# A change to a kernel

A Trainium2 kernel in raw Bass. Each change is traced through the code before it is run; then its result is given, and at the end why.

## The inputs

From the reference program:

~~~python
kernel_name = 'mk_xattn_ffn_d4_seqx_r8_4d8c52'
~~~

The reference program's inputs, by name, type and shape:

~~~text
x: float32 [2, 256, 128]
ctx_1024: float32 [2, 512, 128]
fside_BxS2_0: float32 [2, 512]
L0_xattn_w_out: float32 [128, 128]
L0_xattn_b_out: float32 [128]
L0_ffn_Wg: float32 [128, 8]
L0_ffn_alpha: float32 [8]
L0_ffn_ln_w: float32 [8, 128]
L0_ffn_ln_b: float32 [8, 128]
L0_ffn_fc1_w: float32 [8, 128, 512]
L0_ffn_fc1_b: float32 [8, 512]
L0_ffn_fc2_w: float32 [8, 512, 128]
L0_ffn_fc2_b: float32 [8, 128]
L1_xattn_Wq: float32 [128, 128]
L1_xattn_bq: float32 [128]
L1_xattn_Wk: float32 [128, 128]
L1_xattn_bk: float32 [128]
L1_xattn_Wv: float32 [128, 128]
L1_xattn_bv: float32 [128]
L1_xattn_Wo: float32 [128, 128]
L1_xattn_bo: float32 [128]
L1_ffn_index_b: int32 [256]
L1_ffn_index_t: int32 [256]
L1_ffn_sw1: float32 [64, 128]
L1_ffn_sb1: float32 [64]
L1_ffn_sw2: float32 [64, 128]
L1_ffn_sb2: float32 [64]
L1_ffn_sw3: float32 [128, 64]
L1_ffn_sb3: float32 [128]
L1_ffn_s_ln_g: float32 [64]
L1_ffn_s_ln_b: float32 [64]
L1_ffn_sg_w: float32 [1, 128]
L1_ffn_sg_b: float32 [1]
L1_ffn_eg_w: float32 [8, 128]
L1_ffn_eg_b: float32 [8]
L1_ffn_exp_bias: float32 [8]
L1_ffn_ew1: float32 [8, 64, 128]
L1_ffn_eb1: float32 [8, 64]
L1_ffn_ew2: float32 [8, 64, 128]
L1_ffn_eb2: float32 [8, 64]
L1_ffn_ew3: float32 [8, 128, 64]
L1_ffn_eb3: float32 [8, 128]
L1_ffn_sel_ln_g: float32 [64]
L1_ffn_sel_ln_b: float32 [64]
L2_xattn_Wq: float32 [128, 128]
L2_xattn_Wk: float32 [128, 128]
L2_xattn_Wv: float32 [128, 128]
L2_ffn_clip_x: float32 [1]
L2_ffn_clip_down: float32 [1]
L2_ffn_w_gate: float32 [352, 128]
L2_ffn_w_up: float32 [352, 128]
L2_ffn_w_down: float32 [128, 352]
L3_xattn_Wq: float32 [128, 16, 64]
L3_xattn_bq: float32 [16, 64]
L3_xattn_Wk: float32 [128, 16, 64]
L3_xattn_bk: float32 [16, 64]
L3_xattn_Wv: float32 [128, 16, 64]
L3_xattn_bv: float32 [16, 64]
L3_xattn_Wo: float32 [16, 64, 128]
L3_xattn_bo: float32 [128]
L3_ffn_ln1_w: float32 [128]
L3_ffn_ln2_w: float32 [128]
L3_ffn_wqkv: float32 [192, 128]
L3_ffn_wo: float32 [128, 128]
L3_ffn_gate_w: float32 [8, 128]
L3_ffn_w13: float32 [8, 512, 128]
L3_ffn_w2: float32 [8, 128, 256]
~~~

## The kernel

This version passes the check below. Parts that the changes do not touch are left out, as marked.

~~~python
from contextlib import ExitStack
import numpy as np
import concourse.bass as bass
from concourse import mybir
F32 = mybir.dt.float32
BF16 = mybir.dt.bfloat16
I32 = mybir.dt.int32
U32 = mybir.dt.uint32
ALU = mybir.AluOpType
ACT = mybir.ActivationFunctionType
AX_X = mybir.AxisListType.X
ABSMAX = bass.bass_isa.ReduceOp.absmax
P = 128
NT = 4
T = NT * P
B = 2
SQ = T // B
SK = 512
NK = B * SK
KT = NK // P
H = 16
HD = 8
NPART = 3
PAD = 96
MROW = PAD + 4 * NPART
PROWS = NPART * HD
MAXR = 4 * NPART
ROWS_A = MAXR + NPART * PROWS
VW = 32
G = 8
E = 8
F0 = 512
H1 = 64
NU = E + 1
I2 = 352
I2R = I2 - 2 * P
DH3 = 64
KV3 = 4
F3 = 256
EPS = 1e-5
# ... lines 41 to 47 stand in the diff
            clip=2, bv3=1024)
W_A = dict(wo0=P, wg0=E)
W_B = dict(wq1=P, wk1=P, wv1=P, wo1=P)
W_C = dict(w12=NU * P, w3=5 * P)
W_D = dict(wg1=NU, wq2=P, wk2=P, wv2=P, wqkv=192, wo3f=P,
           gate3=E, wo3=8 * P)
def columns(widths):
    at, out = 0, {}
    for name, width in widths.items():
        out[name] = (at, at + width)
        at += width
    return out, at
def mega_kernel(nc, d, out_dram):
    ctx = ExitStack()
    with ctx:
# ... lines 63 to 70 left out
        const_t, C = pack("const_t", CONST)
# ... lines 72 to 76 left out
        Kst = sb("Kst", [P, B, H, SK], BF16)
        Qst = sb("Qst", [P, B, H, SQ], BF16)
        REP = sb("REP", [P, 4 * H * PAD], BF16)
        REPv = REP[:, :].rearrange("p (t h r) -> p t h r", t=4, h=H)
        VX = sb("VX", [P, 8192])
        Vaug = VX[:, 0:4096].rearrange("p (k h w) -> p k h w", k=KT, h=H)
# ... lines 83 to 86 left out
        Kparts = REP[:, 0:NPART * NK].rearrange("p (i k) -> p i k", i=NPART)
        Qparts = REP[:, NPART * NK:NPART * (NK + T)].rearrange("p (i t) -> p i t", i=NPART)
        V3 = Kst[:, :, :, :].rearrange("p b h k -> p (b h k)").bitcast(F32).rearrange("p (k n) -> p k n", k=KT)
# ... lines 90 to 110 left out
        WD2 = dict(gate2=w2_t[:, 0:3 * P], up2=w2_t[:, 3 * P:6 * P], down2=w2_t[:, 6 * P:])
# ... lines 112 to 137 left out
        parts = sb("parts", [P, NPART, 640], BF16)
        Kscr = nc.dram_tensor("k_rows", (B, PROWS, H, SK), BF16).ap()
        Qscr = nc.dram_tensor("q_rows", (B, PROWS + 2 * HD, H, SQ), BF16).ap()
# ... lines 141 to 143 left out
        identb = sb("identb", [P, P], BF16)
        maskb = sb("maskb", [P, 2, P], BF16)
        onesel = sb("onesel", [P, 4, P], BF16)
# ... lines 147 to 153 left out
        mp = sb("mp", [P, 2, 2, NPART, 4], BF16)
# ... lines 155 to 159 left out
        bq3s = sb("bq3s", [P, 8])
        lg = sb("lg", [P, NT, NU])
        v8 = sb("v8", [P, NT, E])
        i8 = sb("i8", [P, NT, E], U32)
        i8f = sb("i8f", [P, NT, E])
        gt = sb("gt", [P, NT, 8])
        oh = sb("oh", [P, 2, NT, E])
        comb = sb("comb", [P, NT, NU])
        combT = sb("combT", [NU, T])
        b9s = sb("b9s", [NU, P])
        tmask = sb("tmask", [P, NT])
        qs = sb("qs", [P, 48])
        ps = ctx.enter_context(nc.psum_tensor("ps", [P, 8, 512], F32))
        def bank(b, n=1):
# ... lines 174 to 180 stand in the diff
            k_loaded00 k_loaded01 k_loaded02 k_loaded03 q_loaded00 q_loaded01 q_loaded02 q_loaded03 k_loaded10 k_loaded11 k_loaded12 k_loaded13 q_loaded10 q_loaded11 q_loaded12 q_loaded13
            parts_ready rep_dve rep_act rep_pool rep_turned stack_dve stack_act
            var_ready rstd_ready xn_ready xn_turned lnT_ready
            smax_ready smax_read m_ready m_turned mrow_ready st_ready p_ready pv_ready ot_ready
            ot_turned o_ready onat_turned onatT_ready proj_ready x_ready
            k1_ready v1_ready v1_read logit_ready comb_ready comb_turned combT_ready hd_ready
            h_ready act_ready y_ready y_added gate_exp gate_diff
            u_ready hh_ready silu_ready c_ready sq_ready var1_ready std1_ready z_ready z_turned zT_dve zT_act
            b9_ready b9_read
            kv2_ready kv2_read q2_ready q2_read s2_ready nm2_ready p2_ready p2_turned pt2_ready
            wscale_ready wq_ready wq_turned wq_read ax_ready ax_all scales_ready clip_exp xq_ready xq_turned
            xqT_ready g2_ready sg_ready hq_ready y2_ready y2_read y2_turned
            k3_ready k3_act v3_ready v3_act v3_biased q3_ready q3_out bq3_ready
            s3_ready nm3_ready p3_ready scaled3_ready t3_ready pt3_ready pv3_ready o3_ready
            qkv_ready
            stored""".split()
        S = {n: sem(n) for n in names}
# ... lines 198 to 200 left out
        for t in range(NT):
            tiles += [("4", t, KV3), ("r", t, H)]
# ... lines 203 to 221 left out
        def stack_copy(eng, n, tl, h0, nh):
            kind, t, _ = tiles[tl]
            src = bankb(lot_bank(n))[0:PAD, 0:nh * P].rearrange("p (h t) -> p h t", h=nh)
            to = K4[0:PAD, h0:h0 + nh, t * P:(t + 1) * P] if kind == "4" else \
                Qst[0:PAD, t // 2, h0:h0 + nh, (t % 2) * P:(t % 2 + 1) * P]
            return eng.tensor_copy(to, src) if eng is nc.vector else eng.copy(to, src)
        def spread(eng, n):
# ... lines 229 to 231 left out
            eng.wait_ge(s.parts_ready, NPART * (n // 4) + j + 1)
# ... lines 233 to 236 left out
            src = parts[:, j, at:at + heads * HD].rearrange("p (h o c) -> p h o c", h=heads, o=1)\
                .to_broadcast([P, heads, 3, HD])
            i = eng.copy(to, src) if eng is nc.scalar else eng.tensor_copy(to, src)
            i.then_inc(done, 1)
        def spread_and_stack(eng, to_spread, to_stack):
            odd, done = (1, s.stack_act) if eng is nc.scalar else (0, s.stack_dve)
            def stack_lots(tile):
                for n, (tl, h0, nh) in enumerate(lots):
                    if tl == tile and n % 2 == odd:
                        eng.wait_ge(s.rep_turned, n + 1)
                        stack_copy(eng, n, tl, h0, nh).then_inc(done, 1)
# ... lines 248 to 255 left out
        SCALES = [float(P) ** -0.5, float(HD) ** -0.5, float(HD) ** -0.5]
        PAIRS3 = H // 2 * 2 * B
# ... lines 258 to 264 left out
        def pair3(n):
            g, c, qt = n // 4, n // 2 % 2, n % 2
            b, h0 = group_heads(2, g)
            return g, c, qt, h0 // 2 + c, b
        def group_heads(a, g):
            return g // 4, 4 * (g % 4)
        def add_expert(dve, e, count, b0, y_base=0):
            dve.wait_ge(s.y_ready, y_base + e + 1)
            if count:
                dve.wait_ge(s.y_added, count)
            y = bank(b0 + e % 2).rearrange("p (t n) -> p t n", t=NT)
            for t in range(NT):
                i = dve.scalar_tensor_tensor(out=x[:, t, :], in0=y[:, t, :], scalar=comb[:, t, e:e + 1],
                                             in1=x[:, t, :], op0=ALU.mult, op1=ALU.add)
            i.then_inc(s.y_added, 1)
        @block.sync
        def _(sp):
            def store_keys(phase, b):
                for i in range(NPART):
# ... lines 284 to 292 stand in the diff
            def store_queries(phase, b):
                for i in range(NPART):
                    sp.wait_ge(s.q_split, NPART * (2 * phase + b) + i + 1)
# ... lines 296 to 304 stand in the diff
                            .then_inc(S[f"q_loaded{b}{q}"], 16)
            sp.dma_start(x[:, :, :], d["x"]).then_inc(s.ld_x, 16)
# ... lines 307 to 319 stand in the diff
            store_queries(0, 1)
            load_keys(0, 1)
            load_queries(0, 1)
            sp.dma_start(rows_t[:, :], d["rows"]).then_inc(s.ld_rows, 16)
            sp.dma_start(wa_t[:, :], d["w_a"]).then_inc(s.ld_wa, 16)
            sp.dma_start(cols_t[:, :], d["cols"]).then_inc(s.ld_cols, 16)
            sp.dma_start(wb_t[:, :], d["w_b"]).then_inc(s.ld_wb, 16)
            sp.dma_start(fc1, d["fc1"]).then_inc(s.ld_fc1, 16)
            sp.dma_start(fc2, d["fc2"]).then_inc(s.ld_fc2, 16)
            sp.dma_start(w12, d["w12"]).then_inc(s.ld_w12, 16)
            sp.dma_start(w3s, d["w3s"]).then_inc(s.ld_w3s, 16)
            sp.dma_start(b12, d["b12"]).then_inc(s.ld_b12, 16)
            sp.dma_start(wd_t[:, :], d["w_d"]).then_inc(s.ld_wd, 16)
            sp.wait_ge(s.pv_ready, G)
            sp.dma_start(idx, d["idx"]).then_inc(s.ld_idx, 16)
            sp.wait_ge(s.st_ready, UNIT[1])
            for b in range(B):
                for q in range(4):
                    sp.dma_start(Qst[0:MAXR, b, 4 * q:4 * q + 4, :], d["zeros"]).then_inc(s.ld_zero, 16)
            for b in range(B):
                store_keys(1, b)
                load_keys(1, b)
            sp.wait_ge(s.y_ready, E + 1)
            sp.dma_start(w2_t, d["w_2"]).then_inc(s.ld_w2, 16)
            for b in range(B):
                store_queries(1, b)
                load_queries(1, b)
            sp.dma_start(W3, d["w3"]).then_inc(s.ld_w3, 16)
            sp.wait_ge(s.pv3_ready, G)
            sp.dma_start(w13, d["w13"]).then_inc(s.ld_w13, 16)
            sp.dma_start(w2e, d["w2e"]).then_inc(s.ld_w2e, 16)
            sp.wait_ge(s.y_added, 2 * E)
            sp.dma_start(out_dram, x[:, :, :]).then_inc(s.stored, 16)
            sp.wait_ge(s.stored, 16)
        @block.gpsimd
        def _(pool):
# ... lines 356 to 360 left out
            pool.memset(Qst[0:MAXR, :, :, :].rearrange("p b h t -> p (b h t)").bitcast(F32), 0.0)\
                .then_inc(s.rows_zero, 1)
            pool.memset(nhalf[:, :], -0.5).then_inc(s.setup_pool, 1)
            pool.memset(Vaug[:, :, :, HD:HD + 1], 1.0).then_inc(s.setup_pool, 1)
# ... lines 365 to 371 left out
            pool.wait_ge(s.ld_const, 16)
            pool.tensor_copy(identb[:, :], C["ident"]).then_inc(s.masks_ready, 1)
            pool.tensor_copy(maskb[:, 0, :], C["mask_n"]).then_inc(s.masks_ready, 1)
            pool.tensor_copy(maskb[:, 1, :], C["mask_t"]).then_inc(s.masks_ready, 1)
            pool.wait_ge(s.ld_ctx, 16)
            pool.tensor_copy(Vaug[:, :, :, 0:HD], CTXN.rearrange("p k (h c) -> p k h c", h=H))\
# ... lines 378 to 419 left out
        def _(act):
            def ln_out(k):
# ... lines 422 to 426 left out
                else:
                    act.copy(dst[:, :], bank(0)).then_inc(s.lnT_ready, 1)
            def attention(a):
                scale = SCALES[a]
                for step in range(G + 5):
                    g = step - 2
                    n_units = (UNIT[a + 1] - UNIT[a]) // G
                    for part in range(2):
# ... lines 435 to 444 left out
                        if part == 0 and 0 <= step - 1 < G:
# ... lines 446 to 448 left out
                            b, h0 = group_heads(a, gg)
                            act.copy(Qst[MROW0[a]:MROW0[a] + MAXR, b, h0:h0 + 4, :],
                                     bankb(2)[0:MAXR, 0:SQ].unsqueeze(1).to_broadcast([MAXR, 4, SQ]))\
                               .then_inc(s.mrow_ready, 1)
                    if 0 <= step - 3 < G:
# ... lines 454 to 457 left out
                        act.copy(OT[:, (m % 2) * SQ:(m % 2 + 1) * SQ], bank(7)[:, (m % 2) * SQ:(m % 2 + 1) * SQ])\
# ... lines 459 to 465 left out
            def attention3():
                for n in range(PAIRS3 + LAG):
                    m = n - LAG
                    for half in range(2):
                        if m >= 0:
# ... lines 471 to 476 left out
                            act.copy(to[:, :, qt * P:(qt + 1) * P],
                                     bank(T_BANKS[half]).rearrange("p (k q) -> p k q", k=4))\
                                .then_inc(s.pt3_ready, 1)
                        if n < PAIRS3:
                            i = 2 * n + half
                            act.wait_ge(s.nm3_ready, i + 1)
                            if n >= 4:
                                act.wait_ge(s.t3_ready, 2 * (n - 4) + half + 1)
                            act.activation(P3[:, i % 8, :], bank(S_BANKS[n % 2][half]), ACT.Exp,
                                           bias=nm3[:, i % 8:i % 8 + 1],
                                           accum_out=sum3[:, i % 16:i % 16 + 1]).then_inc(s.p3_ready, 1)
                    if n < 6:
                        queries3(n + 2)
            def onat_out(n):
                act.wait_ge(s.onat_turned, n + 1)
# ... lines 492 to 497 stand in the diff
            act.wait_ge(s.ld_cols, 16)
            ln_out(1)
            ln_out(2)
            act.wait_ge(s.gate_diff, 1)
            act.activation(gt[:, :, 1], gt[:, :, 0], ACT.Exp).then_inc(s.gate_exp, 1)
            for e in range(E):
                for c in range(4):
                    n = 4 * e + c
                    act.wait_ge(s.h_ready, n + 1)
                    if e >= 2:
                        act.wait_ge(s.y_ready, e - 1)
                    act.activation(actT[:, e % 2, c, :], bank(c), ACT.Gelu_apprx_tanh,
                                   bias=CB["fc1_b"][:, n:n + 1]).then_inc(s.act_ready, 1)
            ln_out(3)
# ... lines 512 to 523 left out
            def values3(n0, n1):
                for n in range(n0, n1):
                    k, half = n // 2, n % 2
                    act.wait_ge(s.v3_ready, n + 1)
                    act.copy(V3[:, k, half * 512:(half + 1) * 512], bank(v3_bank(n))).then_inc(s.v3_act, 1)
# ... lines 529 to 538 left out
            for n in range(4):
# ... lines 540 to 542 left out
                act.copy(to, bank(6 + n % 2)).then_inc(s.kv2_read, 1)
# ... lines 544 to 554 left out
            act.wait_ge(s.ld_rows, 16)
# ... lines 556 to 560 left out
            for t in range(NT):
                act.wait_ge(s.p2_turned, t + 1)
                act.copy(PT2[:, t, :, :].rearrange("p k q -> p (k q)"), bank(4 + t))\
# ... lines 564 to 566 left out
            for n in range(3):
                act.wait_ge(s.wq_turned, n + 1)
                if n < 2:
                    i = act.copy(wgT[:, n, :, :].rearrange("p c n -> p (c n)"), bankb(1 + n)[:, 0:3 * P])
                else:
                    act.copy(wdT[:, 0:2, :].rearrange("p c n -> p (c n)"), bankb(3)[:, 0:2 * P])
                    i = act.copy(wdT[0:I2R, 2, :], bankb(3)[0:I2R, 2 * P:3 * P])
# ... lines 574 to 576 left out
            act.copy(xqT[:, :], bankb(0)[:, 0:T]).then_inc(s.xqT_ready, 1)
# ... lines 578 to 607 left out
        def _(dve):
# ... lines 609 to 687 left out
            def attention(a):
                n_banks = (MAXB[a + 1] - MAXB[a]) // G
                for step in range(G + 4):
                    for part in range(8):
# ... lines 692 to 695 left out
                        if 0 <= g < G:
                            o = bank(2)[:, 256:512].rearrange("p (t c w) -> p t c w", t=2, c=4)
                            b, h0 = group_heads(a, g)
                            to = Onat[:, 2 * b:2 * b + 2, HD * h0:HD * h0 + 4 * HD].rearrange(
                                "p t (c w) -> p t c w", c=4)
                            if part == 2:
                                dve.wait_ge(s.ot_turned, groups(a, g) + 1)
                                mark = marked(dve.reciprocal(rden[:, :, :].unsqueeze(3), o[:, :, :, HD:HD + 1]))
                            elif part == 3:
                                dve.wait_ge(s.dve_done, mark)
                                dve.tensor_tensor(to, o[:, :, :, 0:HD],
                                                  rden[:, :, :].unsqueeze(3).to_broadcast([P, 2, 4, HD]),
# ... lines 708 to 755 left out
            def add_row(row):
                link(dve.tensor_tensor(x[:, :, :], x[:, :, :],
                                       row.unsqueeze(1).to_broadcast([P, NT, P]), ALU.add))
            def one_hots(n_hot):
                link(dve.tensor_copy(i8f[:, :, :], i8[:, :, :]))
                for j in range(n_hot):
                    i = dve.tensor_tensor(oh[:, j, :, :], C["eidx"].unsqueeze(1).to_broadcast([P, NT, E]),
                                          i8f[:, :, j:j + 1].to_broadcast([P, NT, E]), ALU.is_equal)
# ... lines 764 to 771 left out
            def mix(j0, j1):
                for j, w in ((0, j0), (1, j1)):
                    i = dve.tensor_tensor(oh[:, j, :, :], oh[:, j, :, :],
                                          gt[:, :, w:w + 1].to_broadcast([P, NT, E]), ALU.mult)
# ... lines 776 to 779 left out
            dve.wait_ge(s.ld_x, 16)
            variances(0)
            dve.wait_ge(s.ld_ctxT, 16)
            split_rows(Kparts[:, :, 0:SK], ctxT[:, 0:SK], rest[:, 0:SK], None, 'k_split')
            normalised(0)
            for b in range(B):
                if b:
                    dve.wait_ge(s.ld_ctxT1, 16)
                    split_rows(Kparts[:, :, SK:NK], ctxT[:, SK:NK], rest[:, 0:SK], None, 'k_split')
                dve.wait_ge(s.xn_turned, 1)
                split_rows(Qparts[:, :, b * SQ:(b + 1) * SQ], bank(7 * b)[:, 0:SQ], rest[:, 0:SQ], None,
                           'q_split')
            add_row(C["bo0"])
# ... lines 793 to 797 left out
            dve.wait_ge(s.ld_cols, 16)
# ... lines 799 to 816 left out
            signal(dve.tensor_tensor(comb[:, :, 0:E], comb[:, :, 0:E],
                                   RB["alpha"].unsqueeze(1).to_broadcast([P, NT, E]), ALU.mult), 'comb_ready')
            def indexed_tokens():
                dve.wait_ge(s.ld_idx, 16)
                link(dve.tensor_copy(idf[:, 0:2, :], idx[:, :, :]))
                for j, n in ((0, B), (1, SQ)):
# ... lines 823 to 825 left out
                for b in range(B):
                    i = dve.tensor_scalar(idf[:, 2 + b, :], idf[:, 0, :], float(b), None, ALU.is_equal)
                link(i)
                for t in range(NT):
                    i = dve.scalar_tensor_tensor(out=eqm[:, t, :], in0=idf[:, 1, :],
                                                 scalar=C["tokpos"][:, t % 2:t % 2 + 1],
# ... lines 832 to 834 left out
            def keys1(b):
                dve.wait_ge(s.k1_ready, b + 1)
                dve.wait_ge(S[f"k_stored{b}"], 16 * NPART)
                split_rows(Kparts[:, :, b * SK:(b + 1) * SK], bank(6), rest[:, 0:SK], CB["bk1"], 'k_split')
            def values1(b):
                dve.wait_ge(s.v1_ready, b + 1)
                dve.tensor_tensor(Vaug[:, 4 * b:4 * b + 4, :, 0:HD],
                                  bank(6).rearrange("p (k h c) -> p k h c", k=4, h=H),
                                  RB["bv1"].rearrange("p (h c) -> p h c", h=H).unsqueeze(1).to_broadcast([P, 4, H, HD]),
# ... lines 844 to 865 left out
            for b in range(B):
                dve.wait_ge(S[f"q_stored{b}"], 16 * (NPART + 2))
                split_rows(Qparts[:, :, b * SQ:(b + 1) * SQ], bank(2)[:, b * SQ:(b + 1) * SQ], rest[:, 0:SQ],
# ... lines 869 to 883 left out
            signal(dve.tensor_tensor(lg[:, :, :], bank(7)[:, 0:NT * NU].rearrange("p (t e) -> p t e", t=NT),
                                   RB["gb"].unsqueeze(1).to_broadcast([P, NT, NU]), ALU.add), 'gate_diff')
# ... lines 886 to 894 left out
            link(dve.tensor_tensor(comb[:, :, 0:E], lg[:, :, 0:E],
                                   RB["ebias"].unsqueeze(1).to_broadcast([P, NT, E]), ALU.add))
# ... lines 897 to 910 left out
            signal(dve.tensor_tensor(comb[:, :, 0:E], oh[:, 0, :, :],
                                   gt[:, :, 1:2].to_broadcast([P, NT, E]), ALU.mult), 'comb_ready')
# ... lines 913 to 926 left out
            for t in range(NT):
                i = dve.tensor_tensor(U[:, t, 0:NU, :], U[:, t, 0:NU, :],
                                      m9[:, t, :].unsqueeze(2).to_broadcast([P, NU, H1]), ALU.subtract)
# ... lines 930 to 946 left out
            for t in range(NT):
                i = dve.tensor_tensor(U[:, t, 0:NU, :], U[:, t, 0:NU, :],
                                      r9[:, t, :].unsqueeze(2).to_broadcast([P, NU, H1]), ALU.mult)
# ... lines 950 to 1030 left out
            dve.memset(V4[:, :, :, HD:HD + 1], 1.0)
            cos4 = C["cos"].rearrange("p (t c) -> p t c", t=NT)
            sin4 = C["sin"].rearrange("p (t c) -> p t c", t=NT)
            for pair in range(2):
                dve.wait_ge(s.qkv_ready, pair + 1)
                src = bank(1 + pair)[:, 0:384].rearrange("p (t n) -> p t n", t=2)
                for j in range(2):
                    t = 2 * pair + j
                    v = src[:, j, 0:160].rearrange("p (h c) -> p h c", c=HD)
                    a1 = qrope[:, t, :].rearrange("p (h c) -> p h c", c=HD)
                    a2 = qrot[:, t, :].rearrange("p (h c) -> p h c", c=HD)
                    cb = cos4[:, t, :].unsqueeze(1).to_broadcast([P, 20, HD])
                    sb_ = sin4[:, t, :].unsqueeze(1).to_broadcast([P, 20, HD])
# ... lines 1044 to 1046 left out
                    i = dve.tensor_copy(V4[:, t, :, 0:HD],
                                        src[:, j, 160:192].rearrange("p (h c) -> p h c", c=HD))
# ... lines 1049 to 1061 left out
            def route():
# ... lines 1063 to 1065 left out
                signal(dve.tensor_tensor(lg[:, :, 0:E], lg[:, :, 0:E], gt[:, :, 0:1].to_broadcast([P, NT, E]),
# ... lines 1067 to 1070 left out
                link(dve.tensor_tensor(lg[:, :, 0:E], lg[:, :, 0:E], gt[:, :, 1:2].to_broadcast([P, NT, E]),
# ... lines 1072 to 1076 left out
                link(dve.tensor_tensor(gt[:, :, 1:3], v8[:, :, 0:2], gt[:, :, 0:1].to_broadcast([P, NT, 2]),
# ... lines 1078 to 1093 left out
        def _(pe):
            ident = C["ident"]
            def turn_xn(k):
                pe.wait_ge(s.xn_ready, k + 1)
                for t in range(NT):
                    i = pe.transpose(bank(0)[:, t * P:(t + 1) * P], xn[:, t, :], ident)
                i.then_inc(s.xn_turned, 1)
            def stack(tile_range):
                for n, (tl, h0, nh) in enumerate(lots):
                    if tl not in tile_range:
                        continue
                    for spread_by in (s.rep_dve, s.rep_act, s.rep_pool):
                        pe.wait_ge(spread_by, tl + 1)
                    if n >= 4:
                        pe.wait_ge(s.stack_act if n % 2 else s.stack_dve, (n - 4) // 2 + 1)
                    for h in range(nh):
                        i = pe.transpose(bankb(lot_bank(n))[0:PAD, h * P:(h + 1) * P],
                                         REPv[:, tl % 4, h0 + h, :], identb[:, :])
                    i.then_inc(s.rep_turned, 1)
            def scores_max(a, g, part):
                b, h0 = group_heads(a, g)
# ... lines 1115 to 1120 stand in the diff
                    if n >= 2:
                        pe.wait_ge(s.smax_read, n - 1)
                    if a < 2:
                        q0, h = (u // 4) * P, h0 + u % 4
                        i = pe.matmul(bank(n % 2), Qst[0:ROWS_A, b, h, q0:q0 + P], Kst[0:ROWS_A, b, h, :],
                                      start=True, stop=True)
                    elif u == 0:
                        for c in range(4):
                            o = bank(n % 2)[:, c * P:(c + 1) * P]
                            pe.matmul(o, Qst[0:PAD, b, h0 + c, 0:P], K4[0:PAD, h0 // 4, b * SQ:b * SQ + P],
                                      start=True, stop=False)
                            i = pe.matmul(o, identb[:, :], maskb[:, 0, :], start=False, stop=True)
                    else:
                        for c in range(2):
                            h = h0 + 2 * (u - 1) + c
                            o = bank(n % 2)[:, c * SQ:(c + 1) * SQ]
                            pe.matmul(o, Qst[0:PAD, b, h, P:SQ], K4[0:PAD, h0 // 4, b * SQ:(b + 1) * SQ],
                                      start=True, stop=False)
                            i = pe.matmul(o[:, P:SQ], identb[:, :], maskb[:, 0, :], start=False, stop=True)
                    i.then_inc(s.smax_ready, 1)
            def scores_exp(a, g, part):
                b, h0 = group_heads(a, g)
                n_units = (UNIT[a + 1] - UNIT[a]) // G
                pe.wait_ge(s.mrow_ready, groups(a, g) + 1)
                for u in range(part * n_units // 4, (part + 1) * n_units // 4):
# ... lines 1146 to 1149 left out
                    if a < 2:
                        h = h0 + u
                        for k in range(4):
                            k0 = k * P
                            ok = o[:, k * SQ:(k + 1) * SQ]
                            i = pe.matmul(ok, Kst[0:ROWS_A, b, h, k0:k0 + P], Qst[0:ROWS_A, b, h, :],
                                          start=True, stop=True)
                    elif u == 0:
                        for c in range(0, 4, 2):
                            ok = o[:, c * SQ:(c + 2) * SQ].rearrange("p (c q) -> p c q", c=2)
                            pe.matmul(ok, K4[0:PAD, h0 // 4, b * SQ:b * SQ + P],
                                      Qst[0:PAD, b, h0 + c:h0 + c + 2, :], start=True, stop=False)
                            for j in range(2):
                                pe.matmul(ok[:, j, :], onesel[0:MROW, c + j, :],
                                          Qst[0:MROW, b, h0 + c + j, :], start=False, stop=False)
                            i = pe.matmul(ok[:, :, 0:P], identb[:, :],
                                          maskb[:, 1, :].unsqueeze(1).to_broadcast([P, 2, P]),
                                          start=False, stop=True)
                    else:
                        ok = o[:, 0:512].rearrange("p (c q) -> p c q", c=4)
                        pe.matmul(ok, K4[0:PAD, h0 // 4, b * SQ + P:(b + 1) * SQ],
                                  Qst[0:PAD, b, h0:h0 + 4, P:SQ], start=True, stop=False)
                        for j in range(4):
                            pe.matmul(ok[:, j, :], onesel[0:MROW, j, :],
                                      Qst[0:MROW, b, h0 + j, P:SQ], start=False, stop=False)
                        i = pe.matmul(ok, identb[:, :], maskb[:, 1, :].unsqueeze(1).to_broadcast([P, 4, P]),
                                      start=False, stop=True)
                    i.then_inc(s.st_ready, 1)
            def turn_max(a, g):
# ... lines 1179 to 1182 left out
                if n == G:
                    pe.wait_ge(s.q_split, 2 * B * NPART)
# ... lines 1185 to 1189 left out
                for t in range(2):
                    i = pe.transpose(bankb(2)[0:12, t * P:(t + 1) * P],
                                     mp[:, g % 2, t, :, :].rearrange("p i h -> p (i h)"), identb[:, :])
                i.then_inc(s.m_turned, 1)
            def probs_values(a, g, chunks):
                n = groups(a, g)
                b, h0 = group_heads(a, g)
                pe.wait_ge(s.p_ready, UNIT[a] + (g + 1) * ((UNIT[a + 1] - UNIT[a]) // G))
                if n == 0:
                    pe.wait_ge(s.setup_pool, 3)
                    pe.wait_ge(s.q_split, B * NPART)
# ... lines 1201 to 1203 left out
                o = bank(7)[:, (n % 2) * SQ:(n % 2 + 1) * SQ]
                if a == 2:
                    for c in range(4 if chunks[0] == 0 else 0):
                        pe.matmul(o[32 * c:32 * c + VW, :], V4[:, 2 * b, h0 // 4, :], pr[:, c * SQ:(c + 1) * SQ],
                                  start=True, stop=False)
                    for c in range(4 if chunks[-1] == 3 else 0):
                        i = pe.matmul(o[32 * c:32 * c + VW, P:SQ], V4[:, 2 * b + 1, h0 // 4, :],
                                      pr[:, 1024 + c * P:1024 + (c + 1) * P], start=False, stop=True)
                else:
                    for k in chunks:
                        for c in range(4):
                            i = pe.matmul(o[32 * c:32 * c + HD + 1, :], Vaug[:, 4 * b + k, h0 + c, 0:HD + 1],
                                          pr[:, c * 1024 + k * SQ:c * 1024 + (k + 1) * SQ],
# ... lines 1217 to 1219 left out
            def turn_out(a, g):
                n = groups(a, g)
                pe.wait_ge(s.ot_ready, n + 1)
                pe.wait_ge(s.mrow_ready, min(groups(a, g) + 3, (a + 1) * G))
                if g:
                    pe.wait_ge(s.o_ready, groups(a, g))
                m = groups(a, g) % 2
                for t in range(2):
                    i = pe.transpose(bank(2)[:, 256 + t * P:256 + (t + 1) * P],
                                     OT[:, m * SQ + t * P:m * SQ + (t + 1) * P], ident)
                i.then_inc(s.ot_turned, 1)
            def attention(a):
                for step in range(G + 4):
                    for part in range(4):
                        if step < G:
# ... lines 1235 to 1241 stand in the diff
                            turn_out(a, step - 4)
                        if part == 2 and 0 <= step - 1 < G:
                            turn_max(a, step - 1)
                        if part and 0 <= step - 3 < G:
                            probs_values(a, step - 3, ([], [0], [1], [2, 3])[part])
            def queries3(r):
                if r >= 2:
                    pe.wait_ge(s.q3_out, r - 1)
                pe.matmul(bank(O_BANKS[r % 2]), W3[:, 0, r * P:(r + 1) * P], lnT[:, :], start=True, stop=True)\
                    .then_inc(s.q3_ready, 1)
            def attention3():
                def scores_pair(n):
                    _, _, qt, r, b = pair3(n)
                    if n >= 2:
# ... lines 1256 to 1258 left out
                    q0 = b * SQ + qt * P
                    for half in range(2):
                        d0 = DH3 * half
                        pe.matmul(bank(S_BANKS[n % 2][half]), Q3[d0:d0 + DH3, r, q0:q0 + P],
                                  K3[d0:d0 + DH3, r, b * SK:(b + 1) * SK], start=True, stop=True)\
                            .then_inc(s.s3_ready, 1)
                def turn_pair(m):
                    for half in range(2):
# ... lines 1267 to 1270 left out
                        for k in range(4):
                            ins = pe.transpose(bank(T_BANKS[half])[:, k * P:(k + 1) * P],
                                               P3[:, i % 8, k * P:(k + 1) * P], ident)
                        ins.then_inc(s.t3_ready, 1)
                def values_part(g, part):
                    b, h0 = group_heads(2, g)
# ... lines 1277 to 1284 left out
                    for k in (2 * (part % 2), 2 * (part % 2) + 1):
                        for c in range(2):
                            pv = pe.matmul(bank(O_BANKS[g % 2])[DH3 * c:DH3 * (c + 1), r * SQ:(r + 1) * SQ],
                                           V3[:, 4 * b + k, DH3 * (h0 + 2 * r + c):DH3 * (h0 + 2 * r + c + 1)],
                                           pr[:, (2 * r + c) * 1024 + k * SQ:(2 * r + c) * 1024 + (k + 1) * SQ],
# ... lines 1290 to 1302 left out
            def project(n, a, w):
                pe.wait_ge(s.o_ready, (a + 1) * G)
                for t in range(NT):
                    i = pe.transpose(bank(0)[:, t * P:(t + 1) * P], Onat[:, t, :], ident)
# ... lines 1307 to 1318 left out
                i.then_inc(s.proj_ready, 1)
            def values3(n0, n1):
                for n in range(n0, n1):
                    if n >= 3:
                        pe.wait_ge(s.v3_act, n - 2 if n < 14 else n - 1)
                    pe.matmul(bank(v3_bank(n)), ctxT[:, (n // 2) * P:(n // 2 + 1) * P],
                              W3[:, 2, (n % 2) * 512:(n % 2 + 1) * 512], start=True, stop=True)\
                        .then_inc(s.v3_ready, 1)
            def keep_busy(n, b):
                for _ in range(n):
                    pe.matmul(bank(b), ident, ctxT[:, 0:SK], start=True, stop=True)
            pe.wait_ge(s.ld_const, 16)
            pe.wait_ge(s.ld_ctxT, 16)
            keep_busy(2, 7)
            pe.wait_ge(s.xn_ready, 1)
# ... lines 1334 to 1342 stand in the diff
            pe.wait_ge(s.ld_wa, 16)
            project(0, 0, WA["wo0"])
            keep_busy(4, 5)
            turn_xn(1)
            pe.wait_ge(s.lnT_ready, 1)
            for t in range(NT):
                i = pe.matmul(bank(2)[:, t * E:(t + 1) * E], lnT[:, t * P:(t + 1) * P], WA["wg0"],
                              start=True, stop=True)
            i.then_inc(s.logit_ready, 1)
            keep_busy(1, 5)
            turn_xn(2)
            pe.wait_ge(s.ld_cols, 16)
            pe.wait_ge(s.ld_fc1, 16)
            pe.wait_ge(s.ld_fc2, 16)
# ... lines 1357 to 1373 left out
            pe.wait_ge(s.ld_wb, 16)
            pe.wait_ge(s.ld_ctxT1, 16)
            def keys1(b):
                if b:
                    pe.wait_ge(s.k_split, NPART * (B + 1))
                pe.matmul(bank(6), WB["wk1"], ctxT[:, b * SK:(b + 1) * SK], start=True, stop=True)\
                    .then_inc(s.k1_ready, 1)
            def values1(b):
                if b:
                    pe.wait_ge(s.v1_read, b)
                else:
                    pe.wait_ge(s.k_split, NPART * 2 * B)
# ... lines 1386 to 1390 left out
            for e in range(E):
                if e == 1:
                    pe.wait_ge(s.comb_ready, 1)
                    for t in range(NT):
                        i = pe.transpose(bank(7)[0:E, t * P:(t + 1) * P], comb[:, t, 0:E], ident)
                    i.then_inc(s.comb_turned, 1)
                if e + 1 < E:
                    expert_up(e + 1)
                expert_down(e)
                if e in (1, 2):
                    keys1(e - 1)
                if e in (3, 4):
                    values1(e - 3)
            pe.wait_ge(s.combT_ready, 1)
            for t in range(NT):
                i = pe.matmul(bank(3)[:, t * P:(t + 1) * P], combT[0:E, t * P:(t + 1) * P],
                              CB["fc2_b"][0:E, :], start=True, stop=True)
            i.then_inc(s.y_ready, 1)
            keep_busy(4, 7)
            turn_xn(3)
            pe.wait_ge(s.lnT_ready, 3)
# ... lines 1412 to 1417 stand in the diff
            keep_busy(4, 5)
            turn_xn(4)
            pe.wait_ge(s.lnT_ready, 4)
            pe.wait_ge(s.ld_wd, 16)
            pe.wait_ge(s.ld_w12, 16)
            pe.wait_ge(s.ld_w3s, 16)
            for t in range(NT):
                i = pe.matmul(bank(7)[:, t * NU:(t + 1) * NU], lnT[:, t * P:(t + 1) * P], WD["wg1"],
                              start=True, stop=True)
            i.then_inc(s.logit_ready, 1)
            for t in range(NT):
                if t >= 2:
                    pe.wait_ge(s.hh_ready, t - 1)
                for c in range(3):
# ... lines 1432 to 1436 left out
            for t in range(NT):
                i = pe.transpose(bank(6)[0:NU, t * P:(t + 1) * P], comb[:, t, :], ident)
# ... lines 1439 to 1460 left out
            for r in range(5):
                for t in range(NT):
                    i = pe.transpose(bank(r)[:, t * P:(t + 1) * P],
                                     U[:, t, 2 * r:2 * r + 2, :].rearrange("p u n -> p (u n)"), ident)
# ... lines 1465 to 1493 left out
            for t in range(NT):
                pe.matmul(bank(t), rest[:, t * P:(t + 1) * P], KT2[:, (t // 2) * SK:(t // 2 + 1) * SK],
                          start=True, stop=True).then_inc(s.s2_ready, 1)
            def turn_probs(t):
                pe.wait_ge(s.p2_ready, t + 1)
                for k in range(4):
                    i = pe.transpose(bank(4 + t)[:, k * P:(k + 1) * P], P2[:, t, k * P:(k + 1) * P], ident)
# ... lines 1501 to 1516 left out
            for m in range(2):
                for c in range(3):
                    i = pe.transpose(bankb(1 + m)[:, c * P:(c + 1) * P], wq2i[:, m, c, :], identb[:, :])
                i.then_inc(s.wq_turned, 1)
            for c in range(3):
                n = P if c < 2 else I2R
                i = pe.transpose(bankb(3)[0:n, c * P:(c + 1) * P], wd2i[:, c * P:c * P + n], identb[:, :])
# ... lines 1524 to 1526 left out
            for t in range(NT):
                i = pe.transpose(bankb(0)[:, t * P:(t + 1) * P], xqi[:, t, :], identb[:, :])
# ... lines 1529 to 1545 left out
            for t in range(NT):
                i = pe.transpose(bank(7)[:, t * P:(t + 1) * P], rest[:, t * P:(t + 1) * P], ident)
# ... lines 1548 to 1558 left out
            keep_busy(9, 5)
# ... lines 1560 to 1567 left out
            keep_busy(3, 7)
# ... lines 1569 to 1571 left out
            pe.wait_ge(s.ld_onesel, 16)
            attention(2)
            project(3, 2, WD["wo3f"])
            keep_busy(4, 5)
# ... lines 1576 to 1606 left out
def kernel(**inputs):
    import concourse.bacc as bacc
    from concourse.bass_utils import run_bass_kernel_spmd
    from ml_dtypes import bfloat16
    a = {k: np.asarray(v) for k, v in inputs.items()}
    f32 = np.float32
    def pack(widths, parts):
        return np.ascontiguousarray(np.concatenate([np.reshape(parts[k], (P, w)) for k, w in widths.items()], 1))
    def chunks(w):
        return np.moveaxis(w.reshape(*w.shape[:-1], -1, P), -1, 0)
    def row(v):
        return np.broadcast_to(v.reshape(1, -1), (P, v.size))
    def on_top(v):
        return np.concatenate([v, np.zeros((P - v.shape[0], v.shape[1]), v.dtype)], 0)
    i = np.arange(P)
    pos = (np.arange(NT) % 2)[None, :] * P + i[:, None]
    inv_freq = (f32(1.0) / f32(10000.0) ** (np.arange(0, HD, 2, dtype=f32) / f32(HD))).astype(f32)
    angle = pos[:, :, None].astype(f32) * np.concatenate([inv_freq, inv_freq])[None, None, :]
    sign = np.repeat(np.array([-1.0, 1.0], f32), HD // 2)
    const = pack(CONST, dict(
# ... lines 1627 to 1637 stand in the diff
    bsel = np.zeros((P, 5, NU), f32)
    for u in range(NU):
        bsel[H1 * (u % 2):H1 * (u % 2 + 1), u // 2, u] = lb if u < E else a["L1_ffn_s_ln_b"]
    cols = pack(COLS, dict(
        ln0_w=a["L0_ffn_ln_w"].T, ln0_b=a["L0_ffn_ln_b"].T, fc1_b=chunks(a["L0_ffn_fc1_b"]), gcol=gcol,
        bq3=a["L3_xattn_bq"].reshape(8, P).T, bk3=a["L3_xattn_bk"].reshape(8, P).T,
        rms1=a["L3_ffn_ln1_w"], rms2=a["L3_ffn_ln2_w"], bq1=a["L1_xattn_bq"], bk1=a["L1_xattn_bk"], maskk=a["fside_BxS2_0"].reshape(KT, P).T, bsel=bsel,
        fc2_b=on_top(a["L0_ffn_fc2_b"]), b9=on_top(np.concatenate([a["L1_ffn_eb3"], a["L1_ffn_sb3"][None]], 0))))
    rows = pack(ROWS, dict(
        alpha=row(a["L0_ffn_alpha"]), bv1=row(a["L1_xattn_bv"]), bo1=row(a["L1_xattn_bo"]),
        gb=row(np.concatenate([a["L1_ffn_eg_b"], a["L1_ffn_sg_b"]])), ebias=row(a["L1_ffn_exp_bias"]),
        bo3=row(a["L3_xattn_bo"]), clip=row(np.concatenate([a["L2_ffn_clip_x"], a["L2_ffn_clip_down"]])),
        bv3=row(a["L3_xattn_bv"])))
    b1 = np.concatenate([a["L1_ffn_eb1"], a["L1_ffn_sb1"][None]], 0)
    b2 = np.concatenate([a["L1_ffn_eb2"], a["L1_ffn_sb2"][None]], 0)
    w1 = np.concatenate([a["L1_ffn_ew1"], a["L1_ffn_sw1"][None]], 0)
    w2 = np.concatenate([a["L1_ffn_ew2"], a["L1_ffn_sw2"][None]], 0)
    w3 = np.concatenate([a["L1_ffn_ew3"], a["L1_ffn_sw3"][None], np.zeros((1, P, H1), f32)], 0)
# ... lines 1656 to 1662 stand in the diff
        "w_a": pack(W_A, dict(wo0=a["L0_xattn_w_out"].T, wg0=a["L0_ffn_Wg"])),
        "w_b": pack(W_B, dict(wq1=a["L1_xattn_Wq"], wk1=a["L1_xattn_Wk"], wv1=a["L1_xattn_Wv"],
                              wo1=a["L1_xattn_Wo"])),
        "fc1": a["L0_ffn_fc1_w"].transpose(1, 0, 2),
        "fc2": a["L0_ffn_fc2_w"].reshape(E, 4, P, P).transpose(2, 0, 1, 3),
        "w12": np.concatenate([w1, w2], 1).transpose(2, 0, 1).reshape(P, NU * P),
        "b12": row(np.concatenate([b1, b2], 1)),
        "w3s": w3.transpose(0, 2, 1).reshape(5, P, P).transpose(1, 0, 2),
        "w_d": pack(W_D, dict(
            wg1=np.concatenate([a["L1_ffn_eg_w"], a["L1_ffn_sg_w"]], 0).T, wq2=a["L2_xattn_Wq"].T,
            wk2=a["L2_xattn_Wk"].T, wv2=a["L2_xattn_Wv"].T, wqkv=a["L3_ffn_wqkv"].T, wo3f=a["L3_ffn_wo"].T,
            gate3=a["L3_ffn_gate_w"].T, wo3=a["L3_xattn_Wo"].reshape(8, P, P).transpose(1, 0, 2))),
        "w_2": np.concatenate([rows_of_three(a["L2_ffn_w_gate"]).reshape(P, -1),
                               rows_of_three(a["L2_ffn_w_up"]).reshape(P, -1), a["L2_ffn_w_down"]], 1),
        "w3": np.stack([a["L3_xattn_Wq"].reshape(P, -1), a["L3_xattn_Wk"].reshape(P, -1),
# ... lines 1678 to 1680 left out
        "idx": np.broadcast_to(np.stack([a["L1_ffn_index_b"], a["L1_ffn_index_t"]])[None], (P, 2, 256)),
    }
    arrays = {k: np.ascontiguousarray(v) for k, v in arrays.items()}
# ... lines 1684 to 1690 left out
    return np.ascontiguousarray(got.transpose(1, 0, 2)).reshape(B, SQ, P)
~~~

## The check

Each version is built for the chip and then run in the instruction-level simulator with its race detector on. The run must end, and the outputs must be finite and agree with the reference within bounds. A version can fail by a data race, a semaphore race, a deadlock, NaN or inf, wrong values, a read of memory that it has not written, or a refusal by the build. The simulator fills memory that was never written with NaN and refuses most reads of bytes that still belong to an earlier tile.

## Change 1, to the kernel above

~~~diff
--- before.py
+++ after.py
@@ -41,7 +41,7 @@
 ROUND = 1.5 * 2.0 ** 23
 QMAX = 127.0
 NEG = -1e30
-CONST = dict(ident=P, mask_n=P, mask_t=P, cos=NT * HD, sin=NT * HD, tokpos=2, eidx=E, bo0=P)
+CONST = dict(ident=P, mask_n=P, mask_t=P, cos=NT * HD, sin=NT * HD, tokpos=2, eidx=E, selrow=H, bo0=P)
 COLS = dict(ln0_w=E, ln0_b=E, fc1_b=E * 4, gcol=5, bq3=8, bk3=8, rms1=1, rms2=1, bq1=1, bk1=1, maskk=KT,
             bsel=5 * NU, fc2_b=P, b9=P)
 ROWS = dict(alpha=E, bv1=P, bo1=P, gb=NU, ebias=E, bo3=P,
@@ -174,7 +174,7 @@
             return ps[:, b:b + n, :].rearrange("p b n -> p (b n)")
         def bankb(b):
             return ps[:, b, :].bitcast(BF16)
-        names = """ld_const ld_x ld_ctxT ld_ctxT1 ld_ctx ld_cols ld_rows ld_sel ld_onesel ld_zero rows_zero ld_wa ld_wb ld_fc1 ld_fc2
+        names = """ld_const ld_x ld_ctxT ld_ctxT1 ld_ctx ld_cols ld_rows sel_ready ld_onesel ld_zero rows_zero ld_wa ld_wb ld_fc1 ld_fc2
             ld_w12 ld_w3s ld_b12 ld_w2 ld_wd ld_w3 ld_idx ld_w13 ld_w2e
             dve_done pool_done setup_dve setup_pool
             masks_ready k_split q_split k_stored0 k_stored1 q_stored0 q_stored1
@@ -284,9 +284,9 @@
                     sp.wait_ge(s.k_split, NPART * (2 * phase + b) + i + 1)
                     sp.dma_start(Kscr[b, HD * i:HD * (i + 1), :, :].rearrange("c h k -> h c k"),
                                  Kparts[:, i, b * SK:(b + 1) * SK]).then_inc(S[f"k_stored{b}"], 16)
-            def load_keys(phase, b):
+            def load_keys(phase, b, q0=0, q1=4):
                 sp.wait_ge(S[f"k_stored{b}"], 16 * NPART * (phase + 1))
-                for q in range(4):
+                for q in range(q0, q1):
                     for a in range(NPART):
                         sp.dma_start(Kst[MAXR + PROWS * a:MAXR + PROWS * (a + 1), b, 4 * q:4 * q + 4, :],
                                      Kscr[b, :, 4 * q:4 * q + 4, :]).then_inc(S[f"k_loaded{b}{q}"], 16)
@@ -296,9 +296,9 @@
                     for at in ((i, i + NPART) if i < 2 else (i,)):
                         sp.dma_start(Qscr[b, HD * at:HD * (at + 1), :, :].rearrange("c h k -> h c k"),
                                      Qparts[:, i, b * SQ:(b + 1) * SQ]).then_inc(S[f"q_stored{b}"], 16)
-            def load_queries(phase, b):
+            def load_queries(phase, b, q0=0, q1=4):
                 sp.wait_ge(S[f"q_stored{b}"], 16 * (NPART + 2) * (phase + 1))
-                for q in range(4):
+                for q in range(q0, q1):
                     for a in range(NPART):
                         sp.dma_start(Qst[MAXR + PROWS * a:MAXR + PROWS * (a + 1), b, 4 * q:4 * q + 4, :],
                                      Qscr[b, HD * a:HD * a + PROWS, 4 * q:4 * q + 4, :])\
@@ -307,13 +307,13 @@
             sp.dma_start(ctxT[:, 0:SK], d["ctxT"][:, 0:SK]).then_inc(s.ld_ctxT, 16)
             sp.dma_start(const_t[:, :], d["const"]).then_inc(s.ld_const, 16)
             sp.dma_start(ctxT[:, SK:NK], d["ctxT"][:, SK:NK]).then_inc(s.ld_ctxT1, 16)
-            for b in range(B):
-                for q in range(4):
-                    sp.dma_start(Kst[0:MAXR, b, 4 * q:4 * q + 4, :], d["sel"]).then_inc(s.ld_sel, 16)
             store_keys(0, 0)
-            load_keys(0, 0)
+            load_keys(0, 0, 0, 1)
             store_queries(0, 0)
-            load_queries(0, 0)
+            load_keys(0, 0, 1, 2)
+            load_queries(0, 0, 0, 2)
+            load_keys(0, 0, 2, 4)
+            load_queries(0, 0, 2, 4)
             sp.dma_start(onesel[:, :, :], d["onesel"]).then_inc(s.ld_onesel, 16)
             sp.dma_start(CTXN, d["ctx"]).then_inc(s.ld_ctx, 16)
             store_keys(0, 1)
@@ -492,6 +492,12 @@
                 act.copy(OT[:, :], bank(0)).then_inc(s.onatT_ready, 1)
             act.wait_ge(s.setup_dve, 1)
             warm(ACT.Exp)
+            act.wait_ge(s.ld_const, 16)
+            for b in range(B):
+                for q in range(4):
+                    act.copy(Kst[0:MAXR, b, 4 * q:4 * q + 4, :],
+                             C["selrow"][0:MAXR, 4 * q:4 * q + 4].unsqueeze(2).to_broadcast([MAXR, 4, SK]))\
+                        .then_inc(s.sel_ready, 1)
             act.wait_ge(s.setup_pool, 3)
             attention(0)
             onat_out(0)
@@ -1115,6 +1121,8 @@
                 if a < 2 and part == 0:
                     pe.wait_ge(S[f"k_loaded{b}{h0 // 4}"], 16 * NPART * (a + 1))
                     pe.wait_ge(S[f"q_loaded{b}{h0 // 4}"], 16 * NPART * (a + 1))
+                    if a == 0:
+                        pe.wait_ge(s.sel_ready, 4 * b + h0 // 4 + 1)
                 n_banks = (MAXB[a + 1] - MAXB[a]) // G
                 for u in range(part * n_banks // 4, (part + 1) * n_banks // 4):
                     n = MAXB[a] + g * n_banks + u
@@ -1235,7 +1243,8 @@
                             scores_max(a, step, part)
                         if a < 2 and step < 2:
                             for _ in range(3):
-                                pe.matmul(bank(6), identb[0:ROWS_A, :], Kst[0:ROWS_A, 0, 0, :], start=True, stop=True)
+                                pe.matmul(bank(6), identb[:, :], Kparts[:, 0, 0:SK] if a == 0 else onesel[:, :, :],
+                                          start=True, stop=True)
                         if 0 <= step - 2 < G:
                             scores_exp(a, step - 2, part)
                         if part == 0 and 0 <= step - 4 < G:
@@ -1334,9 +1343,8 @@
             for t in range(NT):
                 i = pe.transpose(bank(7 * (t // 2))[:, (t % 2) * P:(t % 2 + 1) * P], xn[:, t, :], ident)
             i.then_inc(s.xn_turned, 1)
-            keep_busy(6, 6)
+            keep_busy(8, 6)
             pe.wait_ge(s.q_split, NPART)
-            pe.wait_ge(s.ld_sel, 16 * 4 * B)
             pe.wait_ge(s.rows_zero, 1)
             pe.wait_ge(s.masks_ready, 1)
             attention(0)
@@ -1412,6 +1420,7 @@
             pe.matmul(bank(2), WB["wq1"], lnT[:, :], start=True, stop=True).then_inc(s.q2_ready, 1)
             keep_busy(6, 7)
             pe.wait_ge(s.ld_zero, 16 * 4 * B)
+            pe.wait_ge(s.ld_onesel, 16)
             pe.wait_ge(s.v1_read, B)
             attention(1)
             project(1, 1, WB["wo1"])
@@ -1627,11 +1636,9 @@
         ident=np.eye(P, dtype=f32), mask_n=np.where(i[None, :] > i[:, None], f32(NEG), f32(0)),
         mask_t=np.where(i[:, None] > i[None, :], f32(NEG), f32(0)), cos=np.cos(angle), sin=np.sin(angle) * sign,
         tokpos=np.stack([i, i + P], 1).astype(f32), eidx=row(np.arange(E, dtype=f32)),
-        bo0=row(a["L0_xattn_b_out"])))
-    sel = np.zeros((4 * NPART, 4, SK), bfloat16)
+        selrow=(i[:, None] % 4 == np.arange(H)[None, :] % 4).astype(f32), bo0=row(a["L0_xattn_b_out"])))
     onesel = np.zeros((P, 4, P), bfloat16)
     for c in range(4):
-        sel[c::4, c] = 1
         onesel[PAD + c:MROW:4, c] = 1
     g, lb = a["L1_ffn_sel_ln_g"], a["L1_ffn_sel_ln_b"]
     gcol = np.stack([np.concatenate([g, g])] * 4 + [np.concatenate([a["L1_ffn_s_ln_g"], np.ones(H1, f32)])], 1)
@@ -1656,7 +1663,7 @@
     def rows_of_three(w):
         return np.concatenate([w, np.ones((3 * P - I2, P), f32)], 0).reshape(3, P, P).transpose(1, 0, 2)
     arrays = {
-        "zeros": np.zeros((4 * NPART, 4, SQ), bfloat16), "const": const, "cols": cols, "rows": rows, "sel": sel, "onesel": onesel,
+        "zeros": np.zeros((4 * NPART, 4, SQ), bfloat16), "const": const, "cols": cols, "rows": rows, "onesel": onesel,
         "x": a["x"].reshape(NT, P, P).transpose(1, 0, 2),
         "ctx": a["ctx_1024"].reshape(KT, P, P).transpose(1, 0, 2),
         "ctxT": a["ctx_1024"].reshape(NK, P).T,
~~~

### Trace

1. Hunks in order.
- CONST gains `selrow=H` (16 fp32 columns) before `bo0`.
- In the names, `ld_sel` becomes `sel_ready`.
- `load_keys` and `load_queries` gain a range `q0, q1`.
- SP drops the eight `d["sel"]` DMAs into `Kst[0:MAXR]` and interleaves the batch-0 loads.
- ACT gains a wait on `ld_const` and eight copies into `Kst[0:MAXR]`, each incrementing `sel_ready`.
- `scores_max` gains a `sel_ready` wait for a == 0.
- The filler matmul into bank 6 reads all of `identb`, plus `Kparts[:, 0, 0:SK]` or `onesel`.
- `keep_busy(6, 6)` becomes 8, and the `ld_sel` wait goes.
- A `ld_onesel` wait is added before `attention(1)`.
- On the host, `selrow` replaces `sel`, and `"sel"` leaves `arrays`.

2. Does the new constant hold the old values? Formerly `sel[c::4, c] = 1`, so row p and in-group head c hold 1 when p % 4 == c, for each of four heads. Now `selrow[p, h]` is 1 when p % 4 == h % 4. The copy for q takes heads 4q..4q+3, whose residues are 0..3. Row 5 at q = 2 gives 1 at h = 9, which is c = 1, as before. The zeros are real zeros. 1.0 and 0.0 are exact in bf16.

3. Is the packing consistent? The host `pack(CONST, ...)` iterates the width dict, so the order follows CONST, and `selrow` is [128, 16]. The device takes its offsets from the same CONST through `pack("const_t", CONST)`. Growth is 64 bytes per partition, too little for a sum. `d`'s construction is left out, but the diff removes `"sel"` from both the host array and its only printed reader.

4. Are the ACT copies legal? `act.copy(Kst[0:MAXR, b, 4 * q:4 * q + 4, :], C["selrow"][...].unsqueeze(2).to_broadcast([MAXR, 4, SK]))` has out [12, 4, 512] and in [12, 4, 512], both in SBUF and starting at partition 0. ScalarE computes in fp32 and may write bf16 to SBUF. The file already uses a broadcast input on `act.copy` for `mrow_ready`.

5. Does the copy read `const_t` before it lands? `act.wait_ge(s.ld_const, 16)` stands in front, and one DMA raises that semaphore by 16. The Trainium skill's DMA page makes the full 16 mean that all the data has landed. That closes it.

6. Is every selector read covered on PE? Group g of attention 0 has b = g // 4 and h0 = 4 * (g % 4), and waits `4 * b + h0 // 4 + 1`. For g = 0 that is 1, for g = 3 it is 4, for g = 4 it is 5, for g = 7 it is 8. The ACT loops emit copy number 4b + q + 1 for (b, q), the same index. Only ACT increments `sel_ready`, and ScalarE's queue is strict FIFO, so value n means the first n copies. The wait sits at part 0, ahead of the group's first matmul. `scores_exp` reads the same group two steps later on PE, behind it. Attention 1 reads the same rows; phase-1 key loads write only from row `MAXR` up, so the rows stay.

7. Do the copies race the key loads? The copies write partitions 0 to 11. `load_keys` writes `MAXR + PROWS * a`, partitions 12 to 83. They are disjoint. `V3` later overwrites Kst through ACT itself, long after PE's waits on the groups. The printed code has no other early writer of `Kst[0:MAXR]`, and the old DMAs wrote there unguarded.

8. Can ACT's new place stall anything? It waits for `ld_const`, and SP issues that DMA third with no wait in front. Apart from `act.wait_ge(s.setup_dve, 1)` in front, the copies wait for nothing else. PE waits for `sel_ready` in group 0; ACT does not need PE before the copies. No cycle appears.

9. SP's new order: `store_keys(0, 0)` needs `k_split` 1..3, from DVE after `ld_ctxT`. `load_keys(0, 0, 0, 1)` needs `k_stored0` 48, all three stores. `store_queries(0, 0)` needs `q_split` 1..3, which needs `xn_turned`; PE produces that after `ld_const`, `ld_ctxT` and `xn_ready`, none of which depends on the later loads. The five query stores give 80, matching `16 * (NPART + 2)`. Ranges 0-1, 1-2, 2-4 for keys and 0-2, 2-4 for queries cover each q once. Each `k_loaded{b}{q}` receives 3 × 16 = 48, as awaited. Batch 1 keeps the defaults 0 to 4, and phase 1 too.

10. Is `Kparts[:, 0, 0:SK]` written before the filler reads it? DVE emits `split_rows(Kparts[:, :, 0:SK], ...)` before the first query split, and PE waits `q_split >= NPART` ahead of `attention(0)`. VectorE's queue is FIFO and the increment comes on completion of a later DVE instruction, so the part-0 write is earlier. All 128 partitions are addressed, so there is no unwritten row.

11. Can those bytes change under the filler? The batch-1 split writes columns SK:NK, and Qparts begins at NPART * NK. The next printed write to columns 0:SK is `keys1(0)`, behind `k1_ready`, which PE raises after `attention(0)`; matmuls complete in program order. The stores only read. The old filler read Kst with no wait tied to its own group's load; the new one drops that dependence.

12. `identb[:, :]` now spans 128 partitions. Pool copies all of it from `C["ident"]` as its first `masks_ready` increment, and PE waits 1. Contraction is 128 on both operands.

13. For a == 1, `onesel[:, :, :]` is [128, 4, 128] bf16, 512 columns, against out `bank(6)` of [128, 512]. Would a rank difference be refused? Other printed matmuls use equal ranks, such as `ok` with a broadcast mask. The count of 512 agrees and fits one bank; the Trainium skill does not say anything of equal ranks. No printed line shows a refusal, so this stays a small doubt.

14. Is `onesel` loaded? `pe.wait_ge(s.ld_onesel, 16)` now precedes `attention(1)`, and SP issues that DMA early, before `store_keys(0, 1)`. No other printed write touches it. For a == 2 the `a < 2` test keeps the filler out.

15. Bank 6 as the target is unchanged. Before `attention(1)` PE waits `v1_read` B, so DVE's read of the bank's values is over. The two extra `keep_busy` matmuls write bank 6 too, while DVE reads the turned queries from banks 0 and 7. All the bank-6 filler matmuls are `start=True, stop=True`, with finite data and no later reader of the result.

16. Weighing: values, counts, producers and aliasing close. The riskiest new access is the filler's read of `Kparts[:, 0, 0:SK]`, closed by `pe.wait_ge(s.q_split, NPART)` with DVE's order. The remaining doubt is the builder's view of the 3-D `onesel` operand against a 2-D output. The forecast is a pass.

Verdict before the run: it passes the check (chance of passing: 85 in 100).

### Result

The version passed the check. It also gave the right result on a Trainium2 chip.

## Why change 1 passed

A near version failed with a data race:

~~~text
RaceCondition: Single-core race (core 0)
WRITE(REP) without proper synchronization with prior op READ(REP) which is PE instruction #650, but this WRITE is only synchronized with PE instructions through #602. The current op is SDMA packets on HWDGE queue of SP (qSPDynamicHW) engines 0,1,2,3,4,5,6,7,8,9,10,11,12,13,14,15 (#154 on engine 0).
Prior Instruction I-4201 :  PE Matmult out=[dt.float32@ps_set+3072:[[4096, 128], [1, 512]]] in=[dt.bfloat16@REP_set:[[6144, 128], [1, 512]], dt.bfloat16@identb_set:[[128, 128], [1, 128]]] start_tensor_calc=True stop_tensor_calc=True tile_size=(128, 128) tile_position=(0, 0) 
[cut]
~~~

From that version to this one:

~~~diff
--- before.py
+++ after.py
@@ -1244,5 +1244,6 @@
                         if a < 2 and step < 2:
                             for _ in range(3):
-                                pe.matmul(bank(6), identb[:, :], Kparts[:, 0, 0:SK], start=True, stop=True)
+                                pe.matmul(bank(6), identb[:, :], Kparts[:, 0, 0:SK] if a == 0 else onesel[:, :, :],
+                                          start=True, stop=True)
                         if 0 <= step - 2 < G:
                             scores_exp(a, step - 2, part)
@@ -1420,4 +1421,5 @@
             keep_busy(6, 7)
             pe.wait_ge(s.ld_zero, 16 * 4 * B)
+            pe.wait_ge(s.ld_onesel, 16)
             pe.wait_ge(s.v1_read, B)
             attention(1)
~~~

The place that could most easily break is the filler matmul in `attention`, which now reads shared staging memory instead of `Kst`. `Kparts` and `Qparts` are views of `REP`. In the near version the filler read `Kparts[:, 0, 0:SK]` in both attentions. The message names a PE matmul with `in=[dt.bfloat16@REP_set...` and `identb_set`, 512 columns, output at element 3072 = 6 × 512 of `ps`, that is bank 6: this filler. The later write is an SDMA packet on SP's queue into `REP`, synchronised with PE only through #602, while the read is #650. Which DMA it is the message does not print; SP's `sp.dma_start(W3, d["w3"])` is a likely candidate, by inference only, since `W3`'s definition is left out.

This version reads `onesel[:, :, :]` when `a == 1`, and `pe.wait_ge(s.ld_onesel, 16)` orders that read after its load. For `a == 0` the `Kparts` read stays; the next printed write of those bytes, in `keys1`, waits for `k1_ready`, raised by PE after `attention(0)`.

The rule, from the message: a DMA's write must be synchronised with every earlier engine read of the same bytes, and a filler whose result nobody uses still counts as a reader.

The trace in hindsight. Steps 10 and 11 close the a == 0 read, and step 14 closes the a == 1 read; together they cover the real risk. Step 11 follows the bytes only to `keys1`, which suffices because the filler leaves `REP` after `attention(0)`. The trace never says why `onesel` replaces `Kparts` for a == 1. Step 13's doubt about a 3-D operand against a 2-D output is settled: the build accepted it.

Step 7's "The printed code has no other early writer of `Kst[0:MAXR]`" stands: no other printed line writes there early. Steps 3 and 7 rest partly on left-out lines. Step 11 is false where it says that the old filler read `Kst` "with no wait tied to its own group's load": it read batch 0, head 0, and `scores_max` at step 0, part 0, which PE runs just before the first filler, waits for `k_loaded00`, the load of those rows.

To carry over. When a filler matmul's operand is moved to a buffer that shares memory with other views, check every later write of those bytes, DMAs included, for a wait that covers the filler's last read in each phase.
